# A change to a kernel

A Trainium2 kernel in Tile. Each change is traced through the code before it is run; then its result is given, and at the end why.

## The inputs

From the reference program:

~~~python
kernel_name = 'mk_gnn_preln_d1_gnn_r8_ca77dd'
_drawn_inputs = setup_inputs
def setup_inputs(seed: int=0):
    np.random.seed(seed)
    _w = jnp.asarray
    def _rec_inputs():
        import jax
        import jax.numpy as jnp
        _gk = jax.random.key(seed)
        x = -0.000202 + 1 * jax.random.normal(jax.random.fold_in(_gk, 1), (6250, 128), jnp.float32)
        src = jax.random.randint(jax.random.fold_in(_gk, 2), (200000,), 0, 6250, jnp.int32)
        dst = jnp.minimum((6250 * jax.random.uniform(jax.random.fold_in(_gk, 3), (200000,)) ** 2.0).astype(jnp.int32), 49999)
        _o = jnp.argsort(dst, stable=True)
        src = src[_o]
        dst = dst[_o]
        edge_attr_20 = jax.random.uniform(jax.random.fold_in(_gk, 11), (200000, 20), jnp.float32, 0.0, 1)
        edge_weight1 = jax.random.uniform(jax.random.fold_in(_gk, 13), (200000, 1), jnp.float32, 0.0, 1)
        return (x, src, dst, edge_attr_20, edge_weight1)
    x, src, dst, edge_attr_20, edge_weight1 = _rec_inputs()
    def _L0_gnn_setup():
        import jax, jax.numpy as jnp
        import numpy as np
        N_ATOMS = 6250
        N_PAIRS = 200000
        F = 128
        NF = 128
        RBF = 20
        LOG2 = float(np.log(2.0))
        def shifted_softplus(x):
            return jax.nn.softplus(x) - LOG2
        key = jax.random.key(seed)
        ks = jax.random.split(key, 12)
        inv = lambda n: 1.0 / np.sqrt(n)
        return {'atomic_embedding': jax.random.normal(ks[0], (N_ATOMS, F), jnp.float32), 'pair_indices': jax.random.randint(ks[1], (2, N_PAIRS), 0, N_ATOMS, jnp.int32), 'f_ij': jax.random.uniform(ks[2], (N_PAIRS, RBF), jnp.float32), 'f_ij_cutoff': jax.random.uniform(ks[3], (N_PAIRS, 1), jnp.float32), 'W_in': jax.random.normal(ks[4], (F, NF), jnp.float32) * inv(F), 'W_f1': jax.random.normal(ks[5], (RBF, NF), jnp.float32) * inv(RBF), 'b_f1': jnp.zeros((NF,), jnp.float32), 'W_f2': jax.random.normal(ks[6], (NF, NF), jnp.float32) * inv(NF), 'b_f2': jnp.zeros((NF,), jnp.float32), 'W_o1': jax.random.normal(ks[7], (NF, F), jnp.float32) * inv(NF), 'b_o1': jnp.zeros((F,), jnp.float32), 'W_o2': jax.random.normal(ks[8], (F, F), jnp.float32) * inv(F), 'b_o2': jnp.zeros((F,), jnp.float32)}
    _L0_gnn_all = _L0_gnn_setup()
    _L0_gnn_in = {k: v for k, v in _L0_gnn_all.items() if k in ('W_in', 'W_f1', 'b_f1', 'W_f2', 'b_f2', 'W_o1', 'b_o1', 'W_o2', 'b_o2')}
    del _L0_gnn_all
    return {'x': x, 'src': src, 'dst': dst, 'edge_attr_20': edge_attr_20, 'edge_weight1': edge_weight1, 'L0_gnn_W_in': _L0_gnn_in['W_in'], 'L0_gnn_W_f1': _L0_gnn_in['W_f1'], 'L0_gnn_b_f1': _L0_gnn_in['b_f1'], 'L0_gnn_W_f2': _L0_gnn_in['W_f2'], 'L0_gnn_b_f2': _L0_gnn_in['b_f2'], 'L0_gnn_W_o1': _L0_gnn_in['W_o1'], 'L0_gnn_b_o1': _L0_gnn_in['b_o1'], 'L0_gnn_W_o2': _L0_gnn_in['W_o2'], 'L0_gnn_b_o2': _L0_gnn_in['b_o2']}
def setup_inputs(seed=0):
    import zlib
    import numpy as np
    out = dict(_drawn_inputs(seed))
    spreads = {'L0_gnn_b_f1': (0.0, 0.1),
     'L0_gnn_b_f2': (0.0, 0.1),
     'L0_gnn_b_o1': (0.0, 0.1),
     'L0_gnn_b_o2': (0.0, 0.1)}
    factors = {}
    for name, (base, spread) in spreads.items():
        noise = np.random.default_rng([zlib.crc32(name.encode()), seed]).standard_normal(out[name].shape)
        drawn = base * np.exp(spread * noise) if base else spread * noise
        out[name] = jnp.asarray(drawn.astype(out[name].dtype))
    for name, factor in factors.items():
        out[name] = (out[name] * factor).astype(out[name].dtype)
    return out
~~~

## The kernel

This version passes the check below. Parts that the changes do not touch are left out, as marked.

~~~python
from contextlib import ExitStack
import concourse.bass as bass
import concourse.tile as tile
from concourse import mybir
from concourse._compat import with_exitstack
F32 = mybir.dt.float32
BF16 = mybir.dt.bfloat16
I32 = mybir.dt.int32
I16 = mybir.dt.int16
F16 = mybir.dt.float16
AF = mybir.ActivationFunctionType
ALU = mybir.AluOpType
AX = mybir.AxisListType
PSUM = bass.MemoryType.PSUM
DRAM = bass.MemoryType.DRAM
SP = mybir.EngineType.SP
EPS = 1e-5
P = 128
SC = 1024
SEG = 512
GRP = 16
CAP = 32
OVC = 64
SLOTS = GRP * CAP + OVC
MP0 = 5
MPGAPS = (3, 2, 3)
MPEND = 4
RND = 6
RKQ = 8
# ... lines 30 to 36 stand in the diff
@with_exitstack
def tile_gnn(ctx: ExitStack, tc: tile.TileContext, x, fB, cT, srcT, srcr, dstr, win_, wf1, wf2, bias, bo1c, wo1,
             wo2, consts, ident, out, n_edges):
    nc = tc.nc
    N = out.shape[0]
    NP = x.shape[0]
    NB, RB, BE = fB.shape
    EP = NB * BE
    KF = 6 * RB
    K1 = KF + 3
    FE = RB * BE // P
    NSC = EP // SC
    HALF = NSC // 2
    spread = big(NSC)
    NCH = -(-n_edges // P)
    NQ = -(-NCH // 4)
    NPT = NP // P
    groups = node_groups(NP)
    tgroups = [(g * 512, min(4, (NP - g * 512) // P)) for g in range(-(-NP // 512))]
    NG = len(groups)
    caps = base_caps(NP, NSC)
    ACC_R = NP + P
    ZR = 10 if ACC_R % 10 == 0 else 1
    K1_END, K2_END, K3_END = 2, 8, 140
    Z2, Z3 = [0,0,1,1,2,2,3,3,4,4], [5+2*j for j in range(10)]
    CE = min(128, EP // P)
    GN = NP // GRP
    mpq = sorted_quads(NQ)
    mpi = {q: n for n, q in enumerate(mpq)}
    units = unit_its(mpq)
    plain = {q: n for n, q in enumerate(q for q in range(NQ) if q not in mpi)}
    scat = [0] * (NQ + 12)
    for q in range(NQ):
        if q not in mpi:
            scat[q + 3] += min(4, NCH - 4 * q)
    for q in mpq[1::2]:
        scat[q + 10] += 1
    RET = max(120, sum(scat) - 64)
    ret_at = min(i for i in range(len(scat)) if sum(scat[:i + 1]) >= RET)
    cp = ctx.enter_context(tc.tile_pool(name="cp", bufs=1))
    dp = ctx.enter_context(tc.tile_pool(name="dp", bufs=1, space=DRAM))
    edge = ctx.enter_context(ExitStack())
    ld = edge.enter_context(tc.tile_pool(name="ld", bufs=3))
    wk = edge.enter_context(tc.tile_pool(name="wk", bufs=2))
    sp_ = edge.enter_context(tc.tile_pool(name="sp", bufs=5))
    ps = edge.enter_context(tc.tile_pool(name="ps", bufs=2, space=PSUM))
    accs = []
    for k in range(NACC):
        a_ = dp.tile([ACC_R, P], F32, name=f"acc{k}")
        accs.append(a_)
    tab = dp.tile([NP * 3, P], BF16, name="tab")
    reld = dp.tile([NSC, SC], BF16, name="reld")
    src16 = dp.tile([NSC, SC], I16, name="src16")
    fsd = dp.tile([NB, 6, RB * BE], BF16, name="fsd")
    dropd = dp.tile([P, EP // P], BF16, name="dropd")
    con = cp.tile([P, 16], F32, name="con")
    loads = {}
    st = {}
    fst = {}
    idt = cp.tile([P, P], F32, name="idt")
    x_sb = cp.tile([P, NPT, P], F32, name="x_sb")
# ... lines 98 to 104 stand in the diff
    srcT_sb = cp.tile([P, EP // P], I16, name="srcT_sb")
    cT_sb = cp.tile([P, EP // P], F32, name="cT_sb")
    wo1_sb = cp.tile([P, P], F32, name="wo1_sb")
    wo2_sb = cp.tile([P, P], F32, name="wo2_sb")
    accT = cp.tile([P, NP], F32, name="accT")
    zero = accT[:, :ACC_R // ZR]
    iot = cp.tile([P, SLOTS], F16, name="iot")
    tri = cp.tile([P, P], BF16, name="tri")
    onesb = cp.tile([P, P], BF16, name="onesb")
    onesf = cp.tile([P, P], F32, name="onesf")
    thr = cp.tile([P, GRP - 1], F32, name="thr")
    ge = cp.tile([P, 4 * RKQ, GRP + 1], BF16, name="ge")
    dropT = cp.tile([P, EP // P], BF16, name="dropT")
    mos = []
    for i in range(2):
        mo_ = cp.tile([P, 132], F32, name=f"mo{i}")
        mos.append(mo_)
    rowid = con[:, 0:1]
    wgt = con[:, 1:2]
    wgt2 = con[:, 2:3]
    trash = con[:, 3:4]
    half = con[:, 4:5]
    lane = con[:, 13:14]
    def zero_piece(eng, k, j, parts=1):
        v = accs[k].rearrange("(p t) f -> p (t f)", p=P).rearrange("p (r e) -> r p e", r=ZR)
        w = ACC_R // ZR // parts
        for h in range(parts):
            eng.dma_start(v[j][:, h * w:(h + 1) * w], zero[:, :w])
    def xt_load(g):
        o, T = groups[g]
        nc.sync.dma_start(x_sb[:, o // P:o // P + T], x[o:o + T * P, :].rearrange("(t p) f -> p t f", p=P))
    pst = {}
    def prep_stat(g):
        o, T = groups[g]
        bn = wk.tile([P, 4, 6], F32, tag="bn", name="bn", bufs=1)
        mv = wk.tile([P, 4, 2], F32, tag="mv", name="mv", bufs=1)
        for t in range(T):
            nc.vector.bn_stats(bn[:, t], x_sb[:, o // P + t])
        for t in range(T):
            nc.vector.bn_aggr(mv[:, t], bn[:, t])
        var = wk.tile([P, 4], F32, tag="var", name="var", bufs=1)
        nc.vector.tensor_scalar(var[:, :T], mv[:, :T, 1], EPS, None, op0=ALU.add)
        pst[g] = {"mv": mv, "var": var}
    def prep_rs0(g):
        T = groups[g][1]
        r0 = wk.tile([P, 4], F32, tag="r0", name="r0", bufs=1)
        nc.scalar.activation(r0[:, :T], pst[g]["var"][:, :T], AF.Ln)
        nc.scalar.activation(r0[:, :T], r0[:, :T], AF.Exp, scale=-0.5)
        pst[g]["r0"] = r0
    def prep_norm(g):
# ... lines 155 to 162 left out
        for t in range(T):
            nc.vector.tensor_scalar(xn[:, t], x_sb[:, o // P + t], pst[g]["mv"][:, t, 0:1], rs[:, t:t + 1],
                                    op0=ALU.subtract, op1=ALU.mult)
        pst[g]["xn"] = xn
    def prep_tp(g):
        T = groups[g][1]
        hps = ps.tile([P, 4, P], F32, tag="B", name="hps", bufs=4)
# ... lines 170 to 177 left out
    def prep_mm(g):
        T = groups[g][1]
        xps = ps.tile([P, 4, P], F32, tag="B", name="xps", bufs=4)
# ... lines 181 to 186 left out
        nc.scalar.copy(x3[:, :T, 0], pst[g]["xs"][:, :T])
        pst[g]["x3"] = x3
    def prep_rm(g):
        T = groups[g][1]
        rm = wk.tile([P, 4, P], F32, tag="rm", name="rm", bufs=1)
        nc.vector.tensor_tensor(rm[:, :T], pst[g]["xs"][:, :T], pst[g]["x3"][:, :T, 0], op=ALU.subtract)
        pst[g]["rm"] = rm
    def prep_x2(g):
        T = groups[g][1]
        nc.scalar.copy(pst[g]["x3"][:, :T, 1], pst[g]["rm"][:, :T])
    def prep_x3(g):
        o, T = groups[g]
        w = T * P
        x3 = pst[g]["x3"]
        nc.vector.tensor_tensor(x3[:, :T, 2], pst[g]["rm"][:, :T], x3[:, :T, 1], op=ALU.subtract)
        tab_write(g)
    def tab_write(g):
        o, T = groups[g]
        nc.sync.dma_start(tab[o * 3:(o + T * P) * 3, :].rearrange("(t p k) f -> p t k f", t=T, k=3),
                          pst[g]["x3"][:, :T])
        del pst[g]
    def fb_load(b):
        t_ = ld.tile([P, FE], F32, tag="fb", name="fb", bufs=2)
        nc.sync.dma_start(t_, fB[b].rearrange("r e -> (r e)").rearrange("(p e) -> p e", p=P))
        fst[b] = {"f": t_}
    def fb_1(b):
        f3 = wk.tile([P, 3, FE], BF16, tag="f3", name="f3", bufs=2)
        nc.scalar.copy(f3[:, 0], fst[b]["f"])
        fst[b]["f3"] = f3
    def fb_2(b):
        fr = wk.tile([P, FE], F32, tag="fr", name="fr", bufs=1)
        nc.vector.tensor_tensor(fr, fst[b]["f"], fst[b]["f3"][:, 0], op=ALU.subtract)
        fst[b]["fr"] = fr
    def fb_3(b):
        nc.scalar.copy(fst[b]["f3"][:, 1], fst[b]["fr"])
    def fb_4(b):
        f3 = fst[b]["f3"]
        nc.vector.tensor_tensor(f3[:, 2], fst[b]["fr"], f3[:, 1], op=ALU.subtract)
        v = fsd[b].rearrange("g (p e) -> p g e", p=P)
        nc.sync.dma_start(v[:, 0:3], f3[:, 0:1].to_broadcast([P, 3, FE]))
        nc.sync.dma_start(v[:, 3:5], f3[:, 1:2].to_broadcast([P, 2, FE]))
        nc.sync.dma_start(v[:, 5:6], f3[:, 2:3])
        del fst[b]
    def load_sc(s):
        n = min(SC, NQ * SEG - s * SC)
        pp, hh, nh = s % HALF, s // HALF, n // SEG
        top = caps[s]
        ft = fts[s % len(fts)]
        b, o = s * SC // BE, s * SC % BE
# ... lines 236 to 249 stand in the diff
        j = q % 2
        z = ps.tile([P, 512], F32, tag="A", name="z", bufs=4)
        nc.tensor.matmul(z, ws, ft[:K1, j * SEG:(j + 1) * SEG], start=True, stop=True)
        st.setdefault(q, {})["z"] = z
    def s1_exp(q):
        e = wk.tile([P, 512], F32, tag="e", name="e")
        nc.scalar.activation(e, st[q]["z"], AF.Abs)
        nc.scalar.activation(e, e, AF.Exp, scale=-1.0)
        st[q]["e"] = e
    def s1_ln(q):
        e = st[q]["e"]
        nc.scalar.activation(e, e, AF.Ln, bias=half, scale=0.5)
        st[q]["l"] = e
# ... lines 263 to 270 stand in the diff
            return
        sb = loads[q // 2][1]
        j = q % 2
        eq = wk.tile([P, 4, P], F32, tag="eq", name="eq")
        nc.vector.tensor_tensor(eq, sb[:, j * SEG:(j + 1) * SEG].rearrange("p (c i) -> p c i", c=4),
                                srcT_sb[:, q * 4:q * 4 + 4].unsqueeze(2).to_broadcast([P, 4, P]), op=ALU.is_equal)
        st[q]["eq"] = eq
    def s1_guard(q):
        a = wk.tile([P, 512], F32, tag="a", name="a")
        nc.vector.scalar_tensor_tensor(a, st[q]["z"], 0.0, st[q]["l"], op0=ALU.max, op1=ALU.add)
        st[q]["a"] = a
    def nchunks(q):
        return min(4, NCH - 4 * q)
    def s2_pe_x(q):
# ... lines 285 to 300 stand in the diff
            nc.scalar.mul(xc[:, c, :], st[q]["xg"][:, c, :], cT_sb[:, 4 * q + c:4 * q + c + 1])
        st[q]["xc"] = xc
    def s2_m(q):
        m = part_new(q) if q in mpi else ms[plain[q] % 2]
        nc.vector.tensor_tensor(m[:, :, :P], st[q]["W"], st[q]["xc"], op=ALU.mult)
        st[q]["m"] = m
    def s3_pe(q):
        if q in mpi:
            return
        m = st[q]["m"]
        st[q]["p"] = []
        for h in range(2):
            pp = ps.tile([P, 2, 256], F32, tag="B", name="pp", bufs=4)
            for c in range(2):
                k = 2 * h + c
                nc.tensor.matmul(pp[:, c, :129], st[q]["eq"][:, k, :], m[:, k, :129], start=True, stop=True)
            st[q]["p"].append(pp)
    def s3_copy(q, h):
        if q in mpi:
            return
        if h == 0:
            st[q]["s"] = sp_.tile([P, 4, 132], F32, tag="s", name="s")
        nc.scalar.copy(st[q]["s"][:, 2 * h:2 * h + 2, :129], st[q]["p"][h][:, :, :129])
    def s3_idx(q):
        if q in mpi:
            return
        s = st[q]["s"]
        jf = sp_.tile([P, 4], F32, tag="jf", name="jf")
        if late.get("jg") != q // 8:
            late["jg"] = q // 8
            late["jd"] = sp_.tile([P, 32], F32, tag="jd", name="jd", bufs=2)
            q8 = q // 8 * 32
            n8 = min(32, EP // P - q8)
            nc.vector.tensor_scalar(late["jd"][:, :n8], srcT_sb[:, q8:q8 + n8], trash, None, op0=ALU.subtract)
        jd = late["jd"][:, 4 * (q % 8):4 * (q % 8) + 4]
        ji = sp_.tile([P, 4], I32, tag="ji", name="ji")
        nc.vector.scalar_tensor_tensor(jf, s[:, :, 128], wgt2, jd, op0=ALU.is_lt, op1=ALU.mult)
        nc.vector.tensor_scalar(ji, jf, trash, None, op0=ALU.add)
        st[q]["ji"] = ji
    def acc_of(k):
        if k < K1_END:
            return 0
        if k < K2_END:
            return k % 2
        if k < K3_END:
            return k % 3
        if k < RET:
            return k % 4
        return 1 + k % 3
    sc_n = [0]
    def scatter(s, ji):
        k = acc_of(sc_n[0])
        sc_n[0] += 1
        nc.gpsimd.indirect_dma_start(out=accs[k][:, :], out_offset=bass.IndirectOffsetOnAxis(ap=ji, axis=0), in_=s,
# ... lines 355 to 357 left out
    def quad_cols(t, q, d, n):
        v = t[:, 4 * q:4 * (q + d * (n - 1)) + 4]
        return v if n == 1 else bass.AP(v.tensor, v.offset, [v.ap[0], [4 * d, n], [1, 4]])
    def rank_group(r):
# ... lines 362 to 369 left out
        nc.vector.tensor_tensor(ge[:, :nc4, 1:GRP], srcf.unsqueeze(2).to_broadcast(n),
                                thr.unsqueeze(1).to_broadcast(n), op=ALU.is_ge)
        G = wk.tile([P, 4 * RKQ, GRP], BF16, tag="G", name="G", bufs=1)
        nc.vector.tensor_tensor(G[:, :nc4], ge[:, :nc4, :GRP], ge[:, :nc4, 1:], op=ALU.subtract)
# ... lines 374 to 381 left out
    def before_me(ps_t, src, w):
# ... lines 383 to 386 left out
        for k in range(1, 4):
            nc.tensor.matmul(o[:, :, k * w:], onesb, v[:, :, :(4 - k) * w], start=False, stop=(k == 3))
    def rank_count(r):
        n = rk[r]["n"]
        t = ps.tile([P, 512], F32, tag="B", name="rkp", bufs=4)
        before_me(t[:, :n * GRP], rk[r]["G"].rearrange("p x g -> p (x g)"), GRP)
        rk[r]["ps"] = t
    def rank_own(r):
        n = rk[r]["n"]
        pr = wk.tile([P, 4 * RKQ, GRP], F32, tag="pr", name="pr", bufs=1)[:, :n]
        nc.vector.tensor_tensor(pr, rk[r]["ps"][:, :n * GRP].rearrange("p (x g) -> p x g", g=GRP), rk[r]["G"],
# ... lines 398 to 403 left out
    def rank_over(r):
        t = ps.tile([P, 512], F32, tag="B", name="rko", bufs=4)
        before_me(t[:, :rk[r]["n"]], rk[r]["ov"], 1)
        rk[r]["po"] = t
    def rank_slot(r):
# ... lines 409 to 415 left out
        nc.vector.scalar_tensor_tensor(tn, po, float(GRP * CAP), a, op0=ALU.add, op1=ALU.subtract)
# ... lines 417 to 425 left out
    def perm_oh(q):
        r, j = divmod(mpi[q], RKQ)
        pm = wk.tile([P, 4, SLOTS], BF16, tag="pm", name="pm")
        for c in range(4):
            nc.vector.tensor_scalar(pm[:, c], iot[:, :SLOTS], rk[r]["pos"][:, 4 * j + c:4 * j + c + 1], None,
                                    op0=ALU.is_equal)
# ... lines 432 to 437 left out
    def part_rem(q, k):
        pt = mp[q]["pt"]
        a = pt[:, :, (k - 1) * P:k * P]
        nc.vector.tensor_tensor(pt[:, :, k * P:(k + 1) * P], a, high(a), op=ALU.subtract)
        if k == 1:
            r, j = divmod(mpi[q], RKQ)
            nc.vector.tensor_copy(pt[:, :, 3 * P:PW], rk[r]["ext"][:, 4 * j:4 * j + 4])
        else:
            del st[q]
    def permute(q, s):
        t = ps.tile([P, 512], F32, tag="B", name="pq", bufs=4)
# ... lines 449 to 452 left out
    def perm_out(q, s):
        a, b = divmod(s, 2)
# ... lines 455 to 457 left out
    def perm_loc(q, a):
        lo = wk.tile([P, 2], F32, tag=f"lo{a}", name="lo", bufs=RND + 2 + 2 * a)
        nc.vector.tensor_scalar(lo, mp[q]["ms", a][:, :, 3 * P], float(GN // 2), None, op0=ALU.add)
        mp[q]["lo", a] = lo
    def over_pe(q):
        h = mpi[q] % 2 * OVC
        t = ps.tile([P, 512], F32, tag="B", name="po", bufs=4)
# ... lines 465 to 483 left out
    def over_row(q):
        t = ps.tile([P, 512], F32, tag="B", name="orow", bufs=4)
        nc.tensor.matmul(t[:, :P], onesf, mp[q]["dg"], start=True, stop=True)
        mp[q]["row"] = t
    def over_eq(q):
        eq = wk.tile([P, P], F32, tag="oeq", name="oeq", bufs=1)
        nc.vector.tensor_scalar(eq, mp[q].pop("row")[:, :P], mp[q]["so"], None, op0=ALU.is_equal)
        mp[q]["eq"] = eq
    def over_sum(q):
        t = ps.tile([P, 512], F32, tag="B", name="osum", bufs=4)
# ... lines 494 to 499 left out
    def over_ji(q):
        s, so = mp[q]["os"], mp[q]["so"]
        jd = sp_.tile([P, 2], F32, tag="ojd", name="ojd", bufs=2)
        nc.vector.tensor_scalar(jd[:, 0:1], so, float(GN // 2), trash, op0=ALU.add, op1=ALU.subtract)
        nc.vector.scalar_tensor_tensor(jd[:, 1:2], s[:, P + 2:P + 3], wgt2, jd[:, 0:1], op0=ALU.is_lt, op1=ALU.mult)
        ji = sp_.tile([P, 1], I32, tag="oji", name="oji", bufs=2)
# ... lines 506 to 509 left out
    def unit_oh(r, s):
        for q in mpq[r * RND:(r + 1) * RND]:
            so = wk.tile([P, GN], BF16, tag="so", name="so", bufs=RND)
            nc.vector.tensor_scalar(so, iot[:, :GN], mp[q]["lo", s // 2][:, s % 2:s % 2 + 1], None, op0=ALU.is_equal)
            mp[q]["oh"] = so
    un = {}
    def unit_pe(r, s):
        ts = []
        for g in range(4):
            t = ps.tile([P, 512], F32, tag="B", name="un", bufs=4)
            ts.append(t)
        qs = mpq[r * RND:(r + 1) * RND]
        for q in qs:
            for k in range(3):
                for g in range(4):
                    v = slice(g * CAP, (g + 1) * CAP)
                    nc.tensor.matmul(ts[g][:, :GN], mp[q]["ms", s // 2][v, s % 2, k * P:(k + 1) * P], mp[q]["oh"][v],
                                     start=(q == qs[0] and k == 0), stop=(q == qs[-1] and k == 2))
        un[r, s] = ts
    def unit_evac(r, s):
        for g, t in enumerate(un.pop((r, s))):
            o = (4 * s + g) * GN
            v = accT[:, o:o + GN]
            if r == 0:
                nc.vector.tensor_copy(v, t[:, :GN])
            else:
                nc.vector.tensor_tensor(v, t[:, :GN], v, op=ALU.add)
    def s3_scatter(q):
        if q in mpi:
            return
        for c in range(nchunks(q)):
            scatter(st[q]["s"][:, c, :P], st[q]["ji"][:, c:c + 1])
        del st[q]
    idx = {}
    late = {}
    def load_idx(s, lo, hi, tag, **kw):
        dst_sb = wk.tile([HALF, hi - lo], I32, tag=tag, name="dst_sb", **kw)
        nc.sync.dma_start(dst_sb, dstr[s * HALF:(s + 1) * HALF, lo:hi])
        src_i = wk.tile([HALF, hi - lo], I32, tag=tag, name="src_i", **kw)
        nc.sync.dma_start(src_i, srcr[s * HALF:(s + 1) * HALF, lo:hi])
        idx[s, lo] = (dst_sb, src_i)
    def src_cols(a, b):
        t_ = wk.tile([P, b - a], I32, tag="f3", name="srci", bufs=2)
        nc.sync.dma_start(t_, srcT[:, a:b])
        late["srci"] = t_
    def src_narrow(a, b, eng):
        eng.tensor_copy(srcT_sb[:, a:b], late["srci"])
    def src_cast(s, lo, hi, eng, tag, **kw):
        s16 = wk.tile([HALF, hi - lo], I16, tag=tag, name="s16", **kw)
        eng.tensor_copy(s16, idx[s, lo][1])
        nc.sync.dma_start(src16[s * HALF:(s + 1) * HALF, lo:hi], s16)
    with tc.manual_schedule():
        nc.scalar.preload_act_table_set("natural_log_exp_and_others")
        nc.gpsimd.memset(zero, 0.0)
        for j in range(ZR * 4 // 10):
            zero_piece(nc.gpsimd, 0, j)
        fts = []
        for i in range(3):
            ft_ = cp.tile([P, SC], BF16, name=f"ft{i}")
            fts.append(ft_)
            nc.gpsimd.memset(ft_[96:P, :], 1.0)
        nc.gpsimd.iota(iot, pattern=[[1, SLOTS]], base=0, channel_multiplier=0, allow_small_or_imprecise_dtypes=True)
        xt_load(0)
        nc.scalar.dma_start(con, consts)
        fb_load(0)
        nc.scalar.dma_start(idt, ident)
        load_idx(0, 0, SC, "pm")
        nc.sync.dma_start(win_sb, win_)
        nc.sync.dma_start(w1f, wf1)
# ... lines 579 to 590 stand in the diff
        nc.vector.memset(dropT, 0.0)
        nc.vector.memset(ge[:, :, 0:1], 1.0)
        nc.vector.memset(ge[:, :, GRP:], 0.0)
        nc.vector.tensor_scalar(tri, iot[:, :P], lane, None, op0=ALU.is_gt)
        nc.vector.tensor_scalar(thr, iot[:, 1:GRP], float(GN), None, op0=ALU.mult)
        def split3(dst, src, rows, c0, tag):
            p = wk.tile([rows, 3, P], BF16, tag="e", name=f"{tag}_parts")
            r = wk.tile([rows, P], F32, tag="xc", name=f"{tag}_rem")
            nc.vector.tensor_copy(p[:, 0], src)
            nc.vector.tensor_tensor(r, src, p[:, 0], op=ALU.subtract)
            nc.vector.tensor_copy(p[:, 1], r)
            nc.vector.tensor_tensor(p[:, 2], r, p[:, 1], op=ALU.subtract)
            nc.vector.tensor_scalar(dst, p[:, 0], con[:rows, c0:c0 + 1], None, op0=ALU.mult)
            for k in range(1, 3):
                nc.vector.scalar_tensor_tensor(dst, p[:, k], con[:rows, c0 + k:c0 + k + 1], dst, op0=ALU.mult,
# ... lines 606 to 618 stand in the diff
            return rel_f
        def rel_ext(k, rel_f):
            nc.vector.tensor_reduce(ext[:, k:k + 1], rel_f, axis=AX.X, op=ALU.max)
            nc.vector.tensor_reduce(ext[:, 3 + k:4 + k], rel_f, axis=AX.X, op=ALU.min)
        prep_stat(0)
        prep_rs0(0)
        fb_1(0)
        prep_norm(0)
        prep_tp(0)
        fb_2(0)
        prep_relu(0)
        prep_mm(0)
        fb_3(0)
        fb_4(0)
        rel0 = rel(0, 0, SC, "pt")
        prep_x1(0)
        prep_rm(0)
        prep_x2(0)
        prep_x3(0)
        src_cast(0, 0, SC, nc.gpsimd, "pt")
        ws = cp.tile([K1, P], BF16, name="ws")
# ... lines 640 to 649 stand in the diff
        for i in range(2):
            m_ = cp.tile([P, 4, 132], F32, name=f"m{i}")
            nc.vector.tensor_copy(m_[:, :, 128:129], wgt.unsqueeze(1).to_broadcast([P, 4, 1]))
            ms.append(m_)
        for mo_ in mos:
            nc.vector.tensor_copy(mo_[:, P + 2:P + 3], wgt)
        if NQ > 2:
            load_sc(1)
        if NB > 1:
            fb_load(1)
        for j in range(ZR):
            zero_piece(nc.sync, 1, j)
        hooks = {}
        def at(i, point, fn, *a):
            hooks.setdefault((i, point), []).append((fn, a))
        def run(i, point):
            for fn, a in hooks.pop((i, point), []):
                fn(*a)
        def late_cols():
            nc.sync.dma_start(cT_sb[:, CE:], cT[:, CE:])
        at(1 if spread else 0, "D2", rel_ext, 0, rel0)
        if CE < EP // P:
            at(7, "L", late_cols)
            w = -(-(EP // P - CE) // 2)
            for i, a, b in ((11, CE, CE + w), (13, CE + w, EP // P)):
                at(i, "L", src_cols, a, b)
                at(i + 1, "D2", src_narrow, a, b, nc.vector)
        def half_load(k):
            t_ = wk.tile([HALF, 2, SEG], I32, tag="pm", name="half")
            v = slice(k * SEG, (k + 1) * SEG)
            nc.sync.dma_start(t_[:, 0], dstr[HALF:2 * HALF, v])
            nc.sync.dma_start(t_[:, 1], srcr[HALF:2 * HALF, v])
            idx[1, k * SEG] = (t_[:, 0], t_[:, 1])
        def half_piece(k):
            lo, hi = k * SEG, (k + 1) * SEG
            r = rel(1, lo, hi, "x3", bufs=1)
            src_cast(1, lo, hi, nc.vector, "h", bufs=1)
            rel_ext(1 + k, r)
        for k in range(2):
            at(k + 1 if spread else 0, "L", half_load, k)
            at(2 * k + 3 if spread else 0, "D2", half_piece, k)
        for j in range(ZR):
            at(Z2[j] if spread else 0, "L", zero_piece, nc.sync, 2, j)
        for j in range(ZR):
            at(Z3[j] if spread else 0, "L", zero_piece, nc.sync, 3, j)
        for g in range(1, NG):
            if not spread:
                xt_load(g)
                for fn in (prep_stat, prep_rs0, prep_norm, prep_tp, prep_relu, prep_mm, prep_x1, prep_rm, prep_x2,
                           prep_x3):
# ... lines 700 to 723 left out
        def late_loads():
            nc.sync.dma_start(bo2b, bias[1:2, :].to_broadcast([P, P]))
# ... lines 726 to 728 left out
        def late_bias():
            nc.vector.tensor_scalar(nbo1, bo1_sb, -1.0, None, op0=ALU.mult)
            bb = wk.tile([P, 4, P], F32, tag="rm", name="bb", bufs=1)
            nc.vector.tensor_copy(bb[:, 0], bo1_sb.to_broadcast([P, P]))
            bps = ps.tile([P, 4, P], F32, tag="B", name="bps", bufs=4)
# ... lines 734 to 742 left out
        def r0_tp(g):
            T = tgroups[g][1]
            tp = ps.tile([P, 4, P], F32, tag="B", name="rtp", bufs=4)
# ... lines 746 to 753 left out
        def x_bias(t):
            n = min(4, NPT - t)
            v = x_sb[:, t:t + n]
            nc.vector.tensor_tensor(v, v, bo2b.unsqueeze(1).to_broadcast([P, n, P]),
# ... lines 758 to 849 left out
    dmax = cp.tile([P, 1], F32, name="dmax")
    nc.vector.tensor_reduce(dmax, dropT, axis=AX.X, op=ALU.max)
    flagf = cp.tile([HALF, 6], F32, name="flagf")
    nc.vector.tensor_scalar(flagf[:, 0:3], ext[:, 0:3], float(WIN), None, op0=ALU.is_ge)
    nc.vector.tensor_scalar(flagf[:, 3:6], ext[:, 3:6], 0.0, None, op0=ALU.is_lt)
    fps = ps.tile([1, 8], F32, tag="A", name="fps", bufs=4)
    nc.tensor.matmul(fps[:, 0:6], onesc[:HALF], flagf, start=True, stop=True)
    nc.tensor.matmul(fps[:, 6:7], onesc, dmax, start=True, stop=True)
    flag1 = cp.tile([1, 1], F32, name="flag1")
    nc.vector.tensor_reduce(flag1, fps[:, 0:7], axis=AX.X, op=ALU.max)
    flagi = cp.tile([1, 1], I32, name="flagi")
    nc.vector.tensor_scalar(flagi, flag1, 0.0, float(NCH), op0=ALU.is_gt, op1=ALU.mult)
    trips = nc.values_load(flagi, min_val=0, max_val=NCH, skip_runtime_bounds_check_because="0 or the number of chunks")
    with tc.For_i(0, trips, 1) as ci:
        dcol = wk.tile([P, 1], I32, bufs=1, tag="dcol", name="dcol")
        nc.sync.dma_start(dcol, dstr.rearrange("s (e o) -> (s e) o", o=1)[bass.ds(ci * P, P), :])
        rcol = wk.tile([P, 1], BF16, bufs=1, tag="rcol", name="rcol")
        nc.sync.dma_start(rcol, reld.rearrange("s (e o) -> (s e) o", o=1)[bass.ds(ci * P, P), :])
        scol = wk.tile([P, 1], I32, bufs=1, tag="scol", name="scol")
        nc.sync.dma_start(scol, srcr.rearrange("s (e o) -> (s e) o", o=1)[bass.ds(ci * P, P), :])
        ccol = wk.tile([P, 1], F32, bufs=1, tag="ccol", name="ccol")
        nc.sync.dma_start(ccol, cT[:, bass.ds(ci, 1)])
        xcol = wk.tile([P, 1], BF16, bufs=1, tag="xcol", name="xcol")
        nc.sync.dma_start(xcol, dropd[:, bass.ds(ci, 1)])
        sb = wk.tile([P, P], I32, bufs=1, tag="oeq", name="fsb")
        nc.sync.dma_start(sb, srcr.rearrange("s e -> (s e)")[bass.ds(ci * P, P)].unsqueeze(0).to_broadcast([P, P]))
        ft = wk.tile([P, P], BF16, tag="oh", name="fft")
        nc.vector.memset(ft[96:P, :], 1.0)
        fsel = fsd.rearrange("b g (r e) -> b (g r) e", r=RB)
        nc.sync.dma_start(ft[:KF, :], fsel[bass.ds(ci // (BE // P), 1), :, bass.ds((ci % (BE // P)) * P, P)]
                          .rearrange("o m e -> (o m) e"))
        x3 = wk.tile([P, 3, P], BF16, tag="pt", name="fx3")
        nc.gpsimd.indirect_dma_start(out=x3.rearrange("p k f -> p (k f)"), out_offset=None,
                                     in_=tab.rearrange("(n k) f -> n (k f)", k=3),
                                     in_offset=bass.IndirectOffsetOnAxis(ap=dcol[:, 0:1], axis=0))
        ok = wk.tile([P, 4], F32, bufs=1, tag="ok", name="ok")
        nc.vector.tensor_scalar(ok[:, 0:1], rcol, float(WIN), None, op0=ALU.is_ge)
        nc.vector.tensor_scalar(ok[:, 1:2], rcol, 0.0, None, op0=ALU.is_lt)
        nc.vector.tensor_tensor(ok[:, 2:3], ok[:, 0:1], ok[:, 1:2], op=ALU.add)
        nc.vector.scalar_tensor_tensor(ok[:, 3:4], ok[:, 2:3], xcol, ccol, op0=ALU.max, op1=ALU.mult)
        xw = wk.tile([P, P], F32, bufs=1, tag="rm", name="fxw")
        nc.vector.tensor_tensor(xw, x3[:, 0], x3[:, 1], op=ALU.add)
        nc.vector.tensor_tensor(xw, xw, x3[:, 2], op=ALU.add)
        z = ps.tile([P, P], F32, tag="A", name="fz", bufs=4)
        nc.tensor.matmul(z, ws, ft[:K1, :], start=True, stop=True)
        e = wk.tile([P, P], F32, tag="e", name="fe")
        nc.scalar.activation(e, z, AF.Abs)
        nc.scalar.activation(e, e, AF.Exp, scale=-1.0)
        nc.scalar.activation(e, e, AF.Ln, bias=half, scale=0.5)
# ... lines 899 to 905 stand in the diff
        nc.vector.scalar_tensor_tensor(m[:, :P], W, ok[:, 3:4], xw, op0=ALU.mult, op1=ALU.mult)
        eq = wk.tile([P, P], F32, tag="eq", name="feq")
        nc.vector.tensor_tensor(eq, sb, scol.to_broadcast([P, P]), op=ALU.is_equal)
        pp = ps.tile([P, 132], F32, tag="B", name="fpp", bufs=4)
        nc.tensor.matmul(pp[:, :129], eq, m[:, :129], start=True, stop=True)
        s = wk.tile([P, P], F32, bufs=1, tag="dg", name="fs")
        nc.scalar.copy(s, pp[:, :P])
        dlt = wk.tile([P, 2], F32, bufs=1, tag="dlt", name="dlt")
        nc.vector.tensor_scalar(dlt[:, 0:1], scol, trash, None, op0=ALU.subtract)
        nc.vector.scalar_tensor_tensor(dlt[:, 1:2], pp[:, 128:129], wgt2, dlt[:, 0:1], op0=ALU.is_lt, op1=ALU.mult)
        ji = wk.tile([P, 1], I32, bufs=1, tag="fji", name="fji")
        nc.vector.tensor_scalar(ji, dlt[:, 1:2], trash, None, op0=ALU.add)
        nc.gpsimd.indirect_dma_start(out=accs[1][:, :], out_offset=bass.IndirectOffsetOnAxis(ap=ji[:, 0:1], axis=0),
                                     in_=s, in_offset=None, compute_op=ALU.add)
    edge.close()
    la = ctx.enter_context(tc.tile_pool(name="la", bufs=TAIL_AHEAD + 2))
    tk = ctx.enter_context(tc.tile_pool(name="tk", bufs=3))
    pt = ctx.enter_context(tc.tile_pool(name="pt", bufs=2, space=PSUM))
    with tc.manual_schedule():
        tl = {}
        TG = len(tgroups)
        def t_load(g, k):
            o, T = tgroups[g]
            t_ = la.tile([P, 4, P], F32, tag=f"a{k}", name="ta_in")
            nc.sync.dma_start(t_[:, :T], accs[k][o:o + T * P, :].rearrange("(t p) f -> p t f", p=P))
            tl.setdefault(g, {})[k] = t_
        def t_sum1(g):
            T = tgroups[g][1]
            a2 = tl[g][2]
            nc.gpsimd.tensor_tensor(a2[:, :T], a2[:, :T], tl[g][3][:, :T], op=ALU.add)
        def t_sum2(g):
            T = tgroups[g][1]
            a1 = tl[g][1]
            eng = nc.vector if g % 2 else nc.gpsimd
            eng.tensor_tensor(a1[:, :T], a1[:, :T], tl[g][2][:, :T], op=ALU.add)
        def t_tp(g):
            tp = pt.tile([P, 4, P], F32, tag="tp", name="tp")
            for t in range(tgroups[g][1]):
                nc.tensor.transpose(tp[:, t, :], tl[g][1][:, t, :], idt)
            tl[g]["tp"] = tp
        def t_cp(g):
            o, w = tgroups[g][0], tgroups[g][1] * P
            oT = tk.tile([P, 512], F32, tag="oT", name="oT")
            nc.vector.tensor_tensor(oT[:, :w], tl[g]["tp"].rearrange("p t f -> p (t f)")[:, :w], accT[:, o:o + w],
                                    op=ALU.add)
            tl[g]["oT"] = oT
        def t_z(g):
            w = tgroups[g][1] * P
            z = pt.tile([P, 512], F32, tag="z", name="tz", bufs=4)
            nc.tensor.matmul(z[:, :w], wo1_sb, tl[g]["oT"][:, :w], start=True, stop=True)
            tl[g]["z"] = z
        def t_ln(g):
# ... lines 958 to 960 left out
            nc.scalar.activation(e[:, :w], z[:, :w], AF.Abs, bias=bo1_sb)
            nc.scalar.activation(e[:, :w], e[:, :w], AF.Exp, scale=-1.0)
            l = tk.tile([P, 512], F32, tag="l", name="tl")
            nc.scalar.activation(l[:, :w], e[:, :w], AF.Ln, bias=half, scale=0.5)
# ... lines 965 to 1021 left out
def clear(i, busy, n=1):
    while any(i + k in busy for k in range(n)):
        i += 1
    return i
def runs(qs):
    out, k = [], 0
    while k < len(qs):
        n, d = 1, qs[k + 1] - qs[k] if k + 1 < len(qs) else 1
        while k + n < len(qs) and qs[k + n] == qs[k] + n * d:
            n += 1
        out.append((k, qs[k], d, n))
        k += n
    return out
def node_groups(n):
    first = min(EARLY_N, n)
    return [(0, first // P)] + [(o, min(2, (n - o) // P)) for o in range(first, n, 256)]
def big(n_sc):
    return n_sc >= 64
def prep_start(g):
    busy = unit_its(sorted_quads(4 * PREP_GAP * (g + 8)))
    return clear(7 + PREP_GAP * (g - 1), busy, 2) - 1
def base_caps(n, n_sc):
    groups = node_groups(n)
    caps = []
    for s in range(n_sc):
        ready = n
        if big(n_sc) or s < 2:
            for g in range(1, len(groups)):
                if prep_start(g) + 3 >= 2 * s - 4:
                    ready = groups[g][0]
                    break
        caps.append(ready - WIN)
    return caps
def _layout(inputs):
    import numpy as np
    p = "L0_gnn_"
    x = np.asarray(inputs["x"])
    src, dst = np.asarray(inputs["src"]), np.asarray(inputs["dst"])
    f, c = np.asarray(inputs["edge_attr_20"]), np.asarray(inputs["edge_weight1"])
    n, e = x.shape[0], src.shape[0]
    rb = f.shape[1]
    be = 4 * SC
    np_ = -(-n // P) * P
    ep = -(-e // be) * be
    pad = ep - e
    xp = np.pad(x, ((0, np_ - n), (0, 0)))
    fp = np.pad(f, ((0, pad), (0, 0)))
    srcp = np.pad(src, (0, pad))
    dstp = np.pad(dst, (0, pad), mode="edge")
    n_sc = ep // SC
# ... lines 1072 to 1078 stand in the diff
    con[:, 4] = 0.5
    con[:, 13] = lane
    con[:n_sc // 2, 5] = caps[:n_sc // 2]
    con[:n_sc // 2, 6] = caps[n_sc // 2:]
    part = np.array([0, 1, 2, 0, 1, 0])
# ... lines 1084 to 1090 stand in the diff
        "x": xp,
        "fB": fp.reshape(-1, be, rb).transpose(0, 2, 1),
        "cT": np.pad(c[:, 0], (0, pad)).reshape(-1, P).T,
        "srcT": srcp.reshape(-1, P).T,
        "srcr": srcp.reshape(-1, SC),
        "dstr": dstp.reshape(-1, SC),
        "win": np.asarray(inputs[p + "W_in"]),
        "wf1": np.concatenate([wf1] * 6 + [bf1[None]] * 3, 0),
        "wf2": np.asarray(inputs[p + "W_f2"]),
        "bias": np.stack([np.asarray(inputs[p + "b_f2"]), np.asarray(inputs[p + "b_o2"])]),
        "bo1": np.asarray(inputs[p + "b_o1"]).reshape(-1, 1),
        "wo1": np.asarray(inputs[p + "W_o1"]),
        "wo2": np.asarray(inputs[p + "W_o2"]),
        "consts": con,
        "ident": idt,
    }
def kernel(**inputs):
    import numpy as np
    import concourse.bacc as bacc
    from concourse.bass_utils import run_bass_kernel_spmd
    n_nodes, n_edges = inputs["x"].shape[0], inputs["src"].shape[0]
    nc = bacc.Bacc("TRN2", target_bir_lowering=False, num_devices=1)
    arrays, args = {}, []
    for name, a in _layout(inputs).items():
        a = np.ascontiguousarray(a)
        arrays[f"in_{name}_dram"] = a
        args.append(nc.dram_tensor(f"in_{name}_dram", a.shape, mybir.dt.from_np(a.dtype), kind="ExternalInput").ap())
    args.append(nc.dram_tensor("out_0_dram", (n_nodes, P), F32, kind="ExternalOutput").ap())
    with tile.TileContext(nc) as tc:
        tile_gnn(tc, *args, n_edges)
    r = run_bass_kernel_spmd(nc, [arrays], core_ids=[0])
    return r.results[0]["out_0_dram"]
~~~

## The check

Each version is built for the chip and then run in the instruction-level simulator with its race detector on. The run must end, and the outputs must be finite and agree with the reference within bounds. A version can fail by a data race, a semaphore race, a deadlock, NaN or inf, wrong values, a read of memory that it has not written, or a refusal by the build. The simulator fills memory that was never written with NaN and refuses most reads of bytes that still belong to an earlier tile. Tile gives a tile its slot at its first write; tiles of one tag take their slots in the order in which the code first writes them, while other ready work may be reordered; a deadlock over slots is found when the kernel is built.

## Change 1, to the kernel above

~~~diff
--- before.py
+++ after.py
@@ -30,7 +30,8 @@
 PW = 386
 PREP_GAP = 9
 TAIL_AHEAD = 5
-WIN = 42
+WIN = 21
+HB = 64
 NR = 3 * WIN
 NACC = 4
 EARLY_N = 256
@@ -98,7 +99,7 @@
     win_sb = cp.tile([P, P], F32, name="win_sb")
     w1f = wk.tile([K1, P], F32, tag="a", name="w1f")
     w2 = cp.tile([P, P], F32, name="w2")
-    bf = cp.tile([3, P], F32, name="bf")
+    bf = cp.tile([HB + 3, P], F32, name="bf")
     bo2b = cp.tile([P, P], F32, name="bo2b")
     bo1_sb = cp.tile([P, 1], F32, name="bo1_sb")
     nbo1 = cp.tile([P, 1], F32, name="nbo1")
@@ -236,14 +237,18 @@
         nc.sync.dma_start(ft[:KF, :n], fsd[b].rearrange("g (r e) -> (g r) e", r=RB)[:, o:o + n])
         sb = ld.tile([P, SC], I16, tag="sb", name="sb")
         nc.sync.dma_start(sb[:, :n], src16[s:s + 1, :n].to_broadcast([P, n]))
-        rb = ld.tile([NR, SC], BF16, tag="rb", name="rb")
-        nc.sync.dma_start(rb[:, :n], reld[s:s + 1, :n].to_broadcast([NR, n]))
-        wn = ld.tile([NR, 2, P], BF16, tag="wn", name="wn")
+        rb = ld.tile([P, 2, 2 * P], BF16, tag="rb", name="rb")
+        rv = reld[s:s + 1, :n].rearrange("o (j h e) -> o j h e", h=2, e=2 * P)
+        for h in range(2):
+            nc.sync.dma_start(rb[h * HB:(h + 1) * HB, :nh], rv[:, :, h].to_broadcast([HB, nh, 2 * P]))
+        wn = ld.tile([P, 2, 2, P], BF16, tag="wn", name="wn")
         _, regs = nc.values_load_multi_w_load_instructions(
-            base_i[pp:pp + 1, hh, 0:nh], engines=[SP], min_val=0, max_val=top,
+            base_i[pp:pp + 1, hh, 0:4 * nh], engines=[SP], min_val=0, max_val=top,
             skip_runtime_bounds_check_because="clamped on the chip to [0, top]")
-        for j in range(nh):
-            nc.sync.dma_start(wn[:, j, :], tab[bass.ds(regs[j] * 3, NR), :])
+        for k in range(4 * nh):
+            j, c = divmod(k, 4)
+            h = c // 2 * HB
+            nc.sync.dma_start(wn[h:h + NR, j, c % 2, :], tab[bass.ds(regs[k] * 3, NR), :])
         loads[s] = (ft, sb, rb, wn)
     def s1_pe(q):
         ft = loads[q // 2][0]
@@ -263,8 +268,8 @@
     def s1_oh(q):
         rb = loads[q // 2][2]
         j = q % 2
-        oh = wk.tile([NR, 512], BF16, tag="oh", name="oh")
-        nc.vector.tensor_scalar(oh, rb[:, j * SEG:(j + 1) * SEG], rowid[:NR], None, op0=ALU.is_equal)
+        oh = wk.tile([P, 2 * P], BF16, tag="oh", name="oh")
+        nc.vector.tensor_scalar(oh, rb[:, j], rowid, None, op0=ALU.is_equal)
         st[q]["oh"] = oh
     def s1_eq(q):
         if q in mpi:
@@ -285,16 +290,21 @@
         wn = loads[q // 2][3]
         j = q % 2
         xg = ps.tile([P, 4, P], F32, tag="A", name="xg", bufs=4)
-        for c in range(4):
-            nc.tensor.matmul(xg[:, c, :], st[q]["oh"][:, c * P:(c + 1) * P], wn[:, j, :], start=True, stop=True)
+        W = ps.tile([P, 4, P], F32, tag="A", name="W", bufs=4)
+        oh = st[q]["oh"]
+        for h in range(2):
+            o, b = h * HB, (1 - h) * HB
+            nc.tensor.matmul(W[:, 2 * h:2 * h + 2].rearrange("p c f -> p (c f)"), ones3[b:b + 3],
+                             b2rep[b:b + 3].rearrange("k c f -> k (c f)"), start=(h == 0), stop=False)
+            for c in range(2):
+                nc.tensor.matmul(xg[:, 2 * h + c, :], oh[o:o + NR, c * P:(c + 1) * P], wn[o:o + NR, j, c, :],
+                                 start=True, stop=True)
         st[q]["xg"] = xg
+        st[q]["W"] = W
     def s2_pe_w(q):
-        W = ps.tile([P, 4, P], F32, tag="A", name="W", bufs=4)
-        nc.tensor.matmul(W.rearrange("p c f -> p (c f)"), ones3, b2rep.rearrange("k c f -> k (c f)"),
-                         start=True, stop=False)
+        W = st[q]["W"]
         for c in range(4):
             nc.tensor.matmul(W[:, c, :], st[q]["a"][:, c * P:(c + 1) * P], w2, start=False, stop=(c == 3))
-        st[q]["W"] = W
     def s2_copy(q):
         xc = wk.tile([P, 4, P], F32, tag="xc", name="xc")
         for c in range(4):
@@ -579,12 +589,14 @@
         src_cols(0, CE)
         src_narrow(0, CE, nc.gpsimd)
         nc.sync.dma_start(w2, wf2)
-        nc.sync.dma_start(bf, bias[0:1, :].to_broadcast([3, P]))
+        nc.vector.memset(bf, 0.0)
+        for b in (0, HB):
+            nc.sync.dma_start(bf[b:b + 3], bias[0:1, :].to_broadcast([3, P]))
         nc.sync.dma_start(cT_sb[:, :CE], cT[:, :CE])
-        base_i = cp.tile([HALF, 2, 2], I32, name="base_i")
+        base_i = cp.tile([HALF, 2, SC // P], I32, name="base_i")
         ext = cp.tile([HALF, 6], F32, name="ext")
         onesc = cp.tile([P, 1], F32, name="onesc")
-        ones3 = cp.tile([3, P], BF16, name="ones3")
+        ones3 = cp.tile([HB + 3, P], BF16, name="ones3")
         nc.vector.memset(onesc, 1.0)
         nc.vector.memset(onesb, 1.0)
         nc.vector.memset(onesf, 1.0)
@@ -606,13 +618,13 @@
                                                op1=ALU.add)
         def rel(s, lo, hi, tag, **kw):
             dst_sb = idx[s, lo][0]
-            k0, k1 = lo // SEG, hi // SEG
+            k0, k1 = lo // P, hi // P
             b_ = base_i[:, s, k0:k1]
-            nc.vector.tensor_scalar(b_, dst_sb[:, ::SEG], con[:HALF, 5 + s:6 + s], 0.0, op0=ALU.min, op1=ALU.max)
+            nc.vector.tensor_scalar(b_, dst_sb[:, ::P], con[:HALF, 5 + s:6 + s], 0.0, op0=ALU.min, op1=ALU.max)
             rel_f = wk.tile([HALF, hi - lo], F32, tag="f3", name="rel_f", bufs=2)
             nc.vector.tensor_tensor(
-                rel_f.rearrange("p (h e) -> p h e", e=SEG), dst_sb.rearrange("p (h e) -> p h e", e=SEG),
-                b_.unsqueeze(2).to_broadcast([HALF, k1 - k0, SEG]), op=ALU.subtract)
+                rel_f.rearrange("p (h e) -> p h e", e=P), dst_sb.rearrange("p (h e) -> p h e", e=P),
+                b_.unsqueeze(2).to_broadcast([HALF, k1 - k0, P]), op=ALU.subtract)
             rel_b = wk.tile([HALF, hi - lo], BF16, tag=tag, name="rel_b", **kw)
             nc.vector.tensor_scalar(rel_b, rel_f, 255.0, None, op0=ALU.min)
             nc.sync.dma_start(reld[s * HALF:(s + 1) * HALF, lo:hi], rel_b)
@@ -640,10 +652,10 @@
         split3(ws, w1f, K1, 7, "w1")
         load_sc(0)
         nc.vector.memset(ones3, 1.0)
-        b2p = cp.tile([3, P], BF16, name="b2p")
-        split3(b2p, bf, 3, 10, "b2")
-        b2rep = cp.tile([3, 4, P], BF16, name="b2rep")
-        nc.gpsimd.tensor_copy(b2rep, b2p.unsqueeze(1).to_broadcast([3, 4, P]))
+        b2p = cp.tile([HB + 3, P], BF16, name="b2p")
+        split3(b2p, bf, HB + 3, 10, "b2")
+        b2rep = cp.tile([HB + 3, 2, P], BF16, name="b2rep")
+        nc.gpsimd.tensor_copy(b2rep, b2p.unsqueeze(1).to_broadcast([HB + 3, 2, P]))
         for j in range(ZR * 4 // 10, ZR):
             zero_piece(nc.gpsimd, 0, j)
         ms = []
@@ -899,7 +911,7 @@
         a = wk.tile([P, P], F32, tag="a", name="fa")
         nc.vector.scalar_tensor_tensor(a, z, 0.0, e, op0=ALU.max, op1=ALU.add)
         W = ps.tile([P, P], F32, tag="A", name="fW", bufs=4)
-        nc.tensor.matmul(W, ones3, b2rep[:, 0, :], start=True, stop=False)
+        nc.tensor.matmul(W, ones3[:3], b2rep[:3, 0, :], start=True, stop=False)
         nc.tensor.matmul(W, a, w2, start=False, stop=True)
         m = wk.tile([P, 132], F32, tag="xc", name="fm")
         nc.vector.tensor_copy(m[:, 128:129], wgt)
@@ -1072,7 +1084,7 @@
     caps = np.array(base_caps(np_, n_sc), np.float32)
     lane = np.arange(P)
     con = np.zeros((P, 16), np.float32)
-    con[:, 0] = lane // 3
+    con[:, 0] = lane % HB // 3
     con[:, 1] = np.power(3.0, 63.0 - lane)
     con[:, 2] = 2.0 * con[:, 1]
     con[:, 3] = np_ + lane
@@ -1084,7 +1096,7 @@
     for r in range(6 * rb + 3):
         con[r, 7 + (part[r // rb] if r < 6 * rb else r - 6 * rb)] = 1.0
     for r in range(3):
-        con[r, 10 + r] = 1.0
+        con[r, 10 + r] = con[HB + r, 10 + r] = 1.0
     idt = np.eye(P).astype(np.float32)
     wf1, bf1 = np.asarray(inputs[p + "W_f1"]), np.asarray(inputs[p + "b_f1"])
     return {
~~~

### Trace

1. The diff, hunk by hunk.
- Constants: `WIN` 42 to 21, so `NR` 126 to 63; new `HB = 64`.
- `bf` grows from [3,128] to [67,128].
- `load_sc`: `rb` becomes [128,2,256], filled by two DMAs; `wn` becomes [128,2,2,128], filled by `4*nh` register-offset DMAs; `4*nh` bases are loaded per call.
- `s1_oh`: `oh` becomes [128,256].
- `s2_pe_x`: now allocates `W` (PSUM tag "A", 4 slots), seeds it with two bias matmuls at partitions 64 and 0, and runs `xg` matmuls at partitions 0 and 64.
- `s2_pe_w`: loses the allocation and the seed.
- Setup: memset of `bf`, two DMAs into it; `base_i` [HALF,2,8]; `ones3` [67,128].
- `rel`: one base per 128 edges.
- `b2p` [67,128], `b2rep` [67,2,128].
- Fallback loop: `ones3[:3]`, `b2rep[:3, 0, :]`.
- Host: `rowid` is `lane % 64 // 3`; selector columns 10..12 also set on rows 64..66.

2. Sizes. NP = 6272, EP = 49*4096 = 200704, NSC = 196, HALF = 98, NCH = 1563, NQ = 391. NQ*SEG = 200192. For s = 0..194, n = 1024 and nh = 2. For s = 195, n = 200192 - 199680 = 512 and nh = 1.

3. Do `rb`, `wn` and `oh` agree on which chunk is where? `"o (j h e) -> o j h e"` puts edge j*512 + h*256 + e at `rb[h*64:(h+1)*64, j, e]`. Both halves are written, so `rb[:, j]` is written on all 128 partitions for j < nh. At s = 195 only q = 390, j = 0 is read. For `wn`: k = 0,1 go to rows 0..62, slots 0,1 of j = 0; k = 2,3 go to rows 64..126, slots 0,1; k = 4..7 repeat for j = 1. The matmul for `xg[:, 2*h + c]` takes `oh[o:o+63, c*128:(c+1)*128]`, edges of chunk 2h+c, and `wn[o:o+63, j, c]`, loaded from `regs[4j+2h+c]`. They match. Rows 63 and 127 of `wn` are never written and `o:o + NR` excludes them. `rowid` on rows 64..126 is 0..20, three rows per node as in `tab`.

4. Bases. `rel(0, 0, SC)` writes `base_i[:, 0, 0:8]` from `dst_sb[:, ::128]`; the two `half_piece` calls write columns 0:4 and 4:8 of half 1. All eight columns have a writer. The highest `tab` row is (ready - 21)*3 + 63 = ready*3, within the prepared rows, since `caps` uses `ready - WIN`. Is a window of 21 enough? Near dst = 6250 the density is 200000/(2*6250) = 16 edges per node, so 128 edges span about 8 nodes. Edges whose base is clamped by the cap lose 21 nodes of window and gain 21 of cap: the covered limit stays `ready`. Anything outside is flagged by `ext >= WIN` and handled by the fallback loop.

5. Eight registers on SP per call instead of two. Whether the loader accepts eight at once is decided by lines outside the print; the Trainium skill does not say.

6. Bias seed operands. `nc.vector.memset(bf, 0.0)` covers rows 3..63, which no DMA writes; the DMAs overlap the memset's bytes and Tile orders them. `split3(b2p, bf, 67, 10)` reads `con[:67, 10..12]`, written by the `consts` DMA; rows 0..2 and 64..66 select the three parts, the rest are zero. Tiles `p` [67,3,128] and `r` [67,128] have the same bytes per partition as before. `b2rep` is written on all 67 rows. `ones3[64:67]` and `b2rep[64:67]` both start at partition 64, a legal tile position. Each seed outputs 256 fp32 columns.

7. Written-bits of `W`. At h = 0 the seed has `start=True`: it clears the bits of the whole bank on four quadrants and writes columns 0..255. At h = 1 `start=False` finds columns 256..511 clear and overwrites. The four `w2` matmuls then find bits set and add. The `xg` matmuls with `start=True` hit another tile, hence another bank. In issue order the arithmetic is right.

8. Do two row tiles write one bank? The TensorE sequence of `s2_pe_x` for any q:
- M1: `W[:, 0:2]`, rows 64..66 (b = 64)
- M2: `xg[:, 0]`, rows 0..62
- M3: `xg[:, 1]`, rows 0..62
- M4: `W[:, 2:4]`, rows 0..2 (b = 0)
- M5: `xg[:, 2]`, rows 64..126
- M6: `xg[:, 3]`, rows 64..126

`xg` is [128,4,128] fp32, 2048 bytes, one bank; `W` likewise. Every output spans all 128 partitions. Before the change all `xg` matmuls contracted over rows from 0 in a single tile. Now bank `xg` receives M3 from the row tile at 0 and M5 from the row tile at 64; bank `W` receives M1 from the tile at 64 and M4 from the tile at 0. The Trainium skill's "PSUM — Partial Sum Buffer" states that different row tiles may not access one bank at the same time, that software must synchronize them, and that disjoint columns do not help.

9. What orders them? Adjacent pairs on different tiles (M1/M2, M4/M5) go to different banks. The same-bank pairs are separated only by queue position. The Trainium skill's "TensorE: Matmul & The Clock Gate" states that matmuls start and end in program order, and that matmuls on different row groups run concurrently. M3 and M4 share row group 0, so M4 follows M3 into the array. Ending in order says M5 ends after M3, not that M5's first write follows M3's last. Nor does it say so of M1 against M4, with two matmuls in between. Tile gives two TensorE instructions queue order only and adds no wait between them, and no printed line adds one. M3 and M5 do not even share bytes. The pairs are unordered writes from two row tiles into one bank, first at q = 0.

10. Slots of tag "A". `W` is now first written at M1, before `xg`. A quad holds `z` until `s1_guard`, `xg` until `s2_copy`, `W` until `s2_m`. Before, `W` took its slot in `s2_pe_w`; now it takes it earlier by the distance from `s2_pe_x` to `s2_pe_w`. With `z` of two quads, `xg` and `W`, four slots suffice unless the previous `W` is still unread; the loop order (lines 758 to 849) is left out.

11. Space. `rb` shrinks from 2048 to 1024 bytes, `wn` grows from 512 to 1024, `oh` and `b2rep` shrink: no growth. The fallback seed uses rows 0..2, written in step 6, with shapes [3,128].

12. Weighing. Indices, bounds, unwritten reads and accumulation bits close in steps 3, 4, 6 and 7. A slot deadlock or a register refusal at build would come earlier but rests on unseen lines. The fault shown by printed lines is step 9: `xg` and `W` are each written from row tiles 0 and 64 with no wait, on every quad. The interleaving spaces the pairs apart, which may be enough if an intervening matmul on the same tile counts as ordering. The forecast is a PSUM bank conflict at the first `s2_pe_x`.

Verdict before the run: it fails with a data race (chance of passing: 40 in 100).

### Result

The version failed with a data race.

~~~text
PsumBankConflict: PSUM bank conflict (core 0): PE WRITE(W_384) and the earlier PE WRITE(W_384) both use PSUM bank 6, partitions 0-31, and nothing orders them: the earlier instruction is PE instruction #10 and engine PE is only synchronized with PE instructions through #4. PSUM collision: two Tensor Engine matmuls from different row tiles (stationary operands at SBUF partitions 64 and 0, tiling mode 32x128) write the same PSUM bank quadrant (partitions 0-127 and 0-127) without ordering. The PE array runs different row tiles of one tiling mode concurrently; on trn2 this is NRT error 1004 (PSUM_COLLISION) at 4 or more fp32 columns per matmul and silently wrong sums at 1-2 columns.
Prior Instruction I-385 :  PE Matmult wait:S[Pool_49]>=8 out=[dt.float32@W_384_set:[[512, 128], [1, 256]]] in=[dt.bfloat16@b2rep_256_set+16384:[[256, 3], [1, 256]], dt.bfloat16@ones3_142_set+8192:[[128, 3], [1, 128]]] start_tensor_calc=True stop_tensor_calc=False tile_size=(32, 128) tile_position=(64, 0) ldweights=False 
Current Instruction I-388 :  PE Matmult out=[dt.float32@W_384_set+256:[[512, 128], [1, 256]]] in=[dt.bfloat16@b2rep_256_set:[[256, 3], [1, 256]], dt.bfloat16@ones3_142_set:[[128, 3], [1, 128]]] start_tensor_calc=False stop_tensor_calc=False tile_size=(32, 128) tile_position=(0, 0) ldweights=False  update:S[PE_49]+=4
~~~

## Trying a fix

Steps 8 and 9 found it. The message's I-385 is M1, the seed from partition 64, and I-388 is M4, the seed from partition 0, both in bank 6. `xg` has the same slip between M2/M3 and M5/M6. `W` needs one row tile; `xg` needs a wait.

~~~diff
--- before.py
+++ after.py
@@ -293,11 +293,16 @@
         W = ps.tile([P, 4, P], F32, tag="A", name="W", bufs=4)
         oh = st[q]["oh"]
+        xc = wk.tile([P, 4, P], F32, tag="xc", name="xc")
         for h in range(2):
-            o, b = h * HB, (1 - h) * HB
-            nc.tensor.matmul(W[:, 2 * h:2 * h + 2].rearrange("p c f -> p (c f)"), ones3[b:b + 3],
-                             b2rep[b:b + 3].rearrange("k c f -> k (c f)"), start=(h == 0), stop=False)
+            o = h * HB
+            nc.tensor.matmul(W[:, 2 * h:2 * h + 2].rearrange("p c f -> p (c f)"), ones3[:3],
+                             b2rep[:3].rearrange("k c f -> k (c f)"), start=(h == 0), stop=False)
             for c in range(2):
                 nc.tensor.matmul(xg[:, 2 * h + c, :], oh[o:o + NR, c * P:(c + 1) * P], wn[o:o + NR, j, c, :],
                                  start=True, stop=True)
+            if h == 0:
+                for c in range(2):
+                    nc.scalar.mul(xc[:, c, :], xg[:, c, :], cT_sb[:, 4 * q + c:4 * q + c + 1])
+        st[q]["xc"] = xc
         st[q]["xg"] = xg
         st[q]["W"] = W
@@ -307,6 +312,6 @@
             nc.tensor.matmul(W[:, c, :], st[q]["a"][:, c * P:(c + 1) * P], w2, start=False, stop=(c == 3))
     def s2_copy(q):
-        xc = wk.tile([P, 4, P], F32, tag="xc", name="xc")
-        for c in range(4):
+        xc = st[q]["xc"]
+        for c in range(2, 4):
             nc.scalar.mul(xc[:, c, :], st[q]["xg"][:, c, :], cT_sb[:, 4 * q + c:4 * q + c + 1])
         st[q]["xc"] = xc
~~~

Both `W` seeds now use row tile 0. The matmuls from partition 64 into `xg` follow two ScalarE reads of that bank; Tile serializes such a pair, and those reads waited for the matmuls from partition 0, so the writes are ordered. No tile is added or enlarged. `xc` takes its slot earlier and TensorE now waits for ScalarE inside `s2_pe_x`, so a slot deadlock through the left-out loop order is the main risk, together with values that the race had hidden. Chance of passing: 76 in 100.

The patched version passed the check.

The run confirms that no conflict remains in `W` or `xg` and that the earlier `xc` slot causes no deadlock; the patched version was not run on a chip. The patch cures the fault. It gives up the seed from partition 64, leaving rows 64..66 of `ones3` and `b2rep` without a printed reader. The wait in `xg` was not tested alone.

## Why change 1 failed

The rule comes from the message and from the Trainium skill's "PSUM — Partial Sum Buffer": matmuls of different row tiles may not write one bank at once, and software must order them. Before the change one seed from partition 0 wrote all of `W`, and every `xg` matmul contracted over rows from 0. If the two writes overlap, a chip is harmed too: that page reports error 1004 at 4 or more fp32 columns, and these write 256.

The trace in hindsight. Steps 8 and 9 decided it. One figure in step 4 is off by one: ready*3 is the exclusive end of the slice, so the highest `tab` row read is ready*3 - 1; the conclusion that the reads stay within the prepared rows holds. The trace led with the pair M3 and M5 in `xg`; the failing run stopped at `W`, so that conflict was never reported, and the patched version puts ScalarE reads of the bank between the two. The first run settles the doubts that rested on unprinted lines: the build accepted eight registers (step 5) and found no deadlock over tag "A" (step 10). Step 12's thought that an intervening matmul "may be enough" is answered: two intervening matmuls gave no ordering in the race detector.

To carry over. When a change moves matmul operands to different start partitions, list for each PSUM tile the row tile of every matmul that writes it. In the race detector, two row tiles of one tiling mode writing the same partition quadrant of one bank need a wait, an explicit drain or separate banks, even at disjoint columns and with other matmuls queued between them.
